# A change to a kernel

A Trainium2 kernel in raw Bass. Each change is traced through the code before it is run; then its result is given, and at the end why.

## The inputs

The reference program's inputs, by name, type and shape:

~~~text
x: float32 [1250, 512]
src: int32 [20000]
dst: int32 [20000]
L0_gnn_W1: float32 [512, 1024]
L0_gnn_att_src1: float32 [4, 256]
L0_gnn_att_dst1: float32 [4, 256]
L0_gnn_b1: float32 [1024]
L0_gnn_W2: float32 [1024, 1024]
L0_gnn_att_src2: float32 [4, 256]
L0_gnn_att_dst2: float32 [4, 256]
L0_gnn_b2: float32 [1024]
L0_gnn_fcW: float32 [1024, 512]
L0_gnn_fcb: float32 [512]
L0_ffn_gate_w: float32 [8, 512]
L0_ffn_gate_b: float32 [8]
L0_ffn_w1: float32 [8, 512, 2048]
L0_ffn_b1: float32 [8, 2048]
L0_ffn_w2: float32 [8, 2048, 512]
L0_ffn_b2: float32 [8, 512]
~~~

## The kernel

This version passes the check below. Parts that the changes do not touch are left out, as marked.

~~~python
import numpy as np
from contextlib import ExitStack
import concourse.bass as bass
from concourse import mybir
from concourse.bass import ds
N, E = 1250, 20000
D, HEADS, HID, C1 = 512, 4, 256, 1024
NE, TOPK, FF = 8, 2, 2048
CAP = int(1.2 * N / NE)
SLOPE, EPS_LN, EPS_SM = 0.2, 1e-5, 1e-16
P = 125
NT = N // P
HALF = 5 * P
HX = HID + 1
FCB = (7, 0, 1)
CE = 125
NCH = E // CE
CR = NCH // 2
GC = 4
NG = NCH // GC
CAPP = 188
TS = CAPP // 2
SLOTS = NE * CAPP
ROW = D + 4
PARTS = 3 * NE
BIG = 2.0 ** 64
BATCHES = ((0, 5), (5, 8), (8, NT))
NO_SLOT = SLOTS
FM = FF // 128
KD = D // 128
KC = C1 // 128
MASKED = 1e30
CNT_W = 512
ATTS = 5
RING = 5
SMALL = 1980
SIDE = 5 * 512
SIDES = 8 * HEADS + 2
def program(nc, x, src, dst, W1, as1, ad1, b1, W2, as2, ad2, b2, fcW, fcb,
            gate_w, gate_b, w1, mb1, w2, mb2, out):
    dt, ALU, ACT, AX = mybir.dt, mybir.AluOpType, mybir.ActivationFunctionType, mybir.AxisListType
    f32, bf16, f16, i32, i16 = dt.float32, dt.bfloat16, dt.float16, dt.int32, dt.int16
    xg = nc.dram_tensor("xg", [SLOTS, ROW], f32, kind="Internal").ap()
    with ExitStack() as ctx:
        def sb(name, shape, d=f32):
            return ctx.enter_context(nc.sbuf_tensor(name, shape, d))
        def sem(name):
            return ctx.enter_context(nc.semaphore(name))
# ... lines 49 to 52 left out
        def view(area, at, n, d=f32):
            size = {f32: 1, i32: 1}.get(d, 2)
            cols = -(-n // size)
            v = area[:, at:at + cols]
            return (v if d == f32 else v.bitcast(d))[:, 0:n], at + cols
# ... lines 58 to 80 left out
        CT, _ = view(areaC, 0, NT * N, i16)
        mask, _ = view(areaC, NT * N // 2, NT * N, bf16)
        CT = CT.rearrange("p (t n) -> p t n", t=NT)
# ... lines 84 to 99 left out
        part, a = view(areaC, a, NT * NE, bf16)
        cnt, a = view(areaC, a, 3 * 2 * NT)
        prob, wm, rank8 = [v.rearrange("p (t e) -> p t e", t=NT) for v in (prob, wm, rank8)]
        part = part.rearrange("p (t e) -> p t e", t=NT)
        oh2 = oh2.rearrange("p (k t a e) -> p k t a e", k=2, t=NT, a=3)
        wm3 = wm3.rearrange("p (t a e) -> p t a e", t=NT, a=3)
        cnt = cnt.rearrange("p (a k t) -> p a k t", a=3, k=2)
        assert a <= NT * N
        cmp1 = cmp1.rearrange("p (t a b) -> p t a b", t=NT, a=NE)
# ... lines 109 to 113 left out
        WSZ = KD * FF
# ... lines 115 to 118 left out
        xgT = areaB[:, WSZ:WSZ + 2 * KD * CAPP].rearrange("p (b k n) -> p b k n", b=2, k=KD)
        work = sb("work", [128, (4 + RING) * HALF + 5 * HX + 512])
        att_bc = work[:, 0:2 * C1].rearrange("p (a c) -> p a c", a=2)
        watt = work[:, 2 * C1:(2 + ATTS) * C1].rearrange("p (a c) -> p a c", a=ATTS)
        ring = work[:, 0:(4 + RING) * HALF].rearrange("p (r n) -> p r n", r=4 + RING)
        rbc = [[ring[:, 0], ring[:, 1]], [ring[:, 2], ring[:, 3]]]
        pring = ring[:, 4:4 + RING]
        osum = work[:, (4 + RING) * HALF:(4 + RING) * HALF + 5 * HX].rearrange("p (t c) -> p t c", t=5)
        a = 4 * C1
        gmm, a = view(work, a, 2)
        gdiag, a = view(work, a, 2 * NG)
        gup, a = view(work, a, NG)
        gdn, a = view(work, a, NG)
        hit, a = view(work, a, NG)
        hit2, a = view(work, a, NG)
        hitv, a = view(work, a, 2 * NG)
        zrow, a = view(work, a, ROW)
        gdiag = gdiag.rearrange("p (a g) -> p a g", a=2)
        hitv = hitv.rearrange("p (a g) -> p a g", a=2)
        prod = work[:, (4 + RING) * HALF + 5 * HX:]
        junkb = work[:, (4 + RING) * HALF:(4 + RING) * HALF + N].bitcast(bf16).rearrange("p (b n) -> p b n", b=2)
        x2 = work[:, 0:NT * D].rearrange("p (t d) -> p t d", t=NT)
        identF = sb("identF", [128, 128])
        identB = sb("identB", [128, 128], bf16)
        byhead = sb("byhead", [PARTS, N])
        rowsA = byhead[0:8, :]
        rows3 = sb("rows3", [PARTS, N], bf16)
        sel = sb("sel", [PARTS, 9, P], bf16)
        xr = areaA[:, WSZ:WSZ + 2 * 2 * ROW].rearrange("p (b t d) -> p b t d", b=2, t=2)
        er = work[:, NT * D:NT * D + 2 * 2 * D].rearrange("p (b t d) -> p b t d", b=2, t=2)
        yT = areaC[:, WSZ + FM * CAPP:WSZ + FM * CAPP + 2 * CAPP].rearrange("p (b n) -> p b n", b=2)
        junk = work[:, NT * D:NT * D + N].bitcast(bf16).rearrange("p (b n) -> p b n", b=2)
        junk2 = work[:, NT * D + N:NT * D + N + P].bitcast(bf16).rearrange("p (b n) -> p b n", b=2)
        small = sb("small", [128, SMALL])
        s = 0
        def sm(n, d=f32):
            nonlocal s
            v, s = view(small, s, n, d)
            return v
        wa = [sm(KD * 8).rearrange("p (k r) -> p k r", k=KD), sm(KC * 8).rearrange("p (k r) -> p k r", k=KC)]
        asd = sm(NT * 8).rearrange("p (t r) -> p t r", t=NT)
        as02 = sm(NT * 4).rearrange("p (t r) -> p t r", t=NT)
        mx = sm(NT * 4).rearrange("p (t r) -> p t r", t=NT)
        mlk = sm(NT * 4).rearrange("p (t r) -> p t r", t=NT)
        rr = sm(NT * 8).rearrange("p (t r) -> p t r", t=NT)
        stat = sm(NT * 6).rearrange("p (t r) -> p t r", t=NT)
        nmean = sm(NT)
# ... lines 166 to 170 left out
        b1cols = sm(128)
        vcols = sm(48)
        gwT = sm(KD * NE).rearrange("p (k e) -> p k e", k=KD)
        gb_bc = sm(NE)
        ones = sm(128)
        tlo = sm(1)
        thi = sm(1)
        bnd = sm(4)
        tri10 = sm(NT)
        bndI = sm(NT, i32)
        red = sm(NT)
        red2 = sm(NT)
        eiota = sm(NE)
        lowE = sm(NE * NE).rearrange("p (a b) -> p a b", a=NE)
        lowP = sm(P)
        g2 = sm(2 * NT).rearrange("p (k t) -> p k t", k=2)
        e2 = sm(2 * NT).rearrange("p (k t) -> p k t", k=2)
        keep = sm(2 * NT).rearrange("p (k t) -> p k t", k=2)
        g2big = sm(2 * NT).rearrange("p (k t) -> p k t", k=2)
        idxI = sm(4, i32).rearrange("p (b t) -> p b t", b=2)
        cols3 = sm(NT * PARTS).rearrange("p (t a r) -> p t a r", t=NT, a=3)
        colsB = sm(NT * 8, bf16).rearrange("p (t r) -> p t r", t=NT)
        gate = sm(8).rearrange("p (b t) -> p b t", b=4)
        slotI = sm(2 * NT, i32).rearrange("p (k t) -> p k t", k=2)
        assert s <= SMALL, s
        vrow = areaA[:, 9400:9400 + 128]
        vrow2 = areaA[:, 9528:9528 + 128]
        vrow3 = areaA[:, 9656:9656 + D]
        PS = ctx.enter_context(nc.psum_tensor("PS", [128, 8 * 512], f32))
        def bank(b, n=512, p=128, at=0):
            return PS[0:p, 512 * b + at:512 * b + at + n]
        (l_edge, l_grp, l_x, l_W1, l_att0, l_att1, l_W2, l_fcW, l_v1, l_v2, l_v3, l_fcb, l_gb, l_zero,
         l_outs) = [sem("l_" + n) for n in
                    "edge grp x W1 att0 att1 W2 fcW v1 v2 v3 fcb gb zero outs".split()]
        l_xr = [sem("l_x0"), sem("l_x1")]
        (pool_const, edge_f, grp_f, edge_T, edge_cols, g_bc, g_cols, g_rows, g_ready, v_T, v_cols) = [
            sem(n) for n in ("pool_const edge_f grp_f edge_T edge_cols g_bc g_cols g_rows g_ready v_T v_cols").split()]
        var_eps, std, xn_ready, xn_T, xnT_ready = [sem(n) for n in "var_eps std xn_ready xn_T xnT_ready".split()]
        oh_ready, oh_free, c_done, ctmp_ready, mask_ready, c_T, ct_ready = [
            sem(n) for n in "oh_ready oh_free c_done ctmp_ready mask_ready c_T ct_ready".split()]
        watt_ready, watt_used, wa_ready = [sem(n) for n in "watt_ready watt_used wa_ready".split()]
        rows_mm, rows_ready, cols_T, cols_ready, mbc, m_tile, h_mm, h_ready, r_cols, r_T, rowsR_ready = [
            sem(n) for n in
            "rows_mm rows_ready cols_T cols_ready mbc m_tile h_mm h_ready r_cols r_T rowsR_ready".split()]
        sel_cur, sel_used, side_mm, side_out, low_ready, top_ready, exp_ready, p_ready, p_used, sums, o_dve, \
            o_act, o_norm = [sem(n) for n in
                             "sel_cur sel_used side_mm side_out low_ready top_ready exp_ready p_ready p_used "
                             "sums o_dve o_act o_norm".split()]
        fc_mm, x2b, x2_ready, xr_used = [sem(n) for n in "fc_mm x2b x2_ready xr_used".split()]
        var2, std2, xn2_ready, xn2_T, xn2T_ready, lg_mm, lg_sub, lg_exp = [
            sem(n) for n in "var2 std2 xn2_ready xn2_T xn2T_ready lg_mm lg_sub lg_exp".split()]
        routed, rt_T, rt_rows, cnt_mm, cnt_used, slots_ready, scat = [
            sem(n) for n in "routed rt_T rt_rows cnt_mm cnt_used slots_ready scat".split()]
        w1_in = [sem("w1_in0"), sem("w1_in1")]
        w2_in = [sem("w2_in0"), sem("w2_in1")]
        xr_in = [sem("xr_in0"), sem("xr_in1")]
        xg_T, xgT_ready, up_mm, up_ready, dn_mm, y_ready, y_T, er_ready = [
            sem(n) for n in "xg_T xgT_ready up_mm up_ready dn_mm y_ready y_T er_ready".split()]
        er_out = sem("er_out")
        er_in = [sem("er_in0"), sem("er_in1")]
        er_zero, idx_ready, meta_step, gate_ready, s_eps, s_inv = [
            sem(n) for n in "er_zero idx_ready meta_step gate_ready s_eps s_inv".split()]
        settled = sem("settled")
        zeros_ready, wide_ready, ln_ready, xc_ready = [
            sem(n) for n in "zeros_ready wide_ready ln_ready xc_ready".split()]
        CONST = {n: i + 1 for i, n in enumerate("ones tlo thi gup gdn tri10 iotaN eiota lowE lowP sel hx number".split())}
        dve_step, act_step, pool_step = sem("dve_step"), sem("act_step"), sem("pool_step")
        class Steps:
            def __init__(self, eng, sm_):
                self.eng, self.sem, self.n = eng, sm_, 0
            def link(self, ins):
                ins.then_inc(self.sem, 1)
                self.n = self.n + 1
                self.eng.wait_ge(self.sem, self.n)
        def groups_of(eng, t):
            v = eng.value_load(bndI[0:1, ds(t, 1)], min_val=0, max_val=CNT_W * 64 * NG - 1)
            lo = v & (CNT_W - 1)
            return lo, lo + ((v // CNT_W) & 63), v // (CNT_W * 64) - lo
        def settle(eng):
            eng.sem_inc(settled, 1)
# ... lines 251 to 288 left out
            def load_rows(e, par):
                sp.dma_start(xr[0:TS, par, :, :],
                             xg[ds(e * CAPP, CAPP), :].rearrange("(t p) d -> p t d", p=TS)).then_inc(xr_in[par], 16)
# ... lines 292 to 296 left out
                    e = q * 2 + par
                    sp.wait_ge(gate_ready, e + 1)
                    settle(sp)
                    sp.wait_ge(xg_T, 2 * e + 2)
                    settle(sp)
                    load_rows(e + 2, par)
                    sp.wait_ge(up_mm, FM * e + FM)
                    sp.dma_start(w1s[par][:, :, :], w1_v[ds(e + 2, 1)].rearrange("a p k c -> p (a k) c")).then_inc(w1_in[par], 16)
                    sp.wait_ge(dn_mm, 4 * e + 4)
                    sp.dma_start(w2s[par][:, :, :], w2_v[ds(e + 2, 1)].rearrange("a p k c -> p (a k) c")).then_inc(w2_in[par], 16)
        @block.gpsimd
        def _(pool):
            st = Steps(pool, pool_step)
            g = nc.gpsimd
            st.link(g.memset(identF[:], 0.0))
            st.link(g.affine_select(out=identF[:], in_=identF[:], compare_op=ALU.not_equal, fill=1.0, base=0,
                                    pattern=[[-1, 128]], channel_multiplier=1))
            g.memset(maskedC[:], MASKED)
            g.memset(ones[:], 1.0).then_inc(pool_const, 1)
            g.iota(tlo[0:NT, :], pattern=[[0, 1]], base=0, channel_multiplier=P,
                   allow_small_or_imprecise_dtypes=True).then_inc(pool_const, 1)
            g.iota(thi[0:NT, :], pattern=[[0, 1]], base=P - 1, channel_multiplier=P,
                   allow_small_or_imprecise_dtypes=True).then_inc(pool_const, 1)
            g.iota(gup[0:NT, :], pattern=[[1, NG]], base=1, channel_multiplier=0,
                   allow_small_or_imprecise_dtypes=True).then_inc(pool_const, 1)
            g.iota(gdn[0:NT, :], pattern=[[-1, NG]], base=NG, channel_multiplier=0,
                   allow_small_or_imprecise_dtypes=True).then_inc(pool_const, 1)
            st.link(g.memset(tri10[0:NT, :], 1.0))
            g.affine_select(out=tri10[0:NT, :], in_=tri10[0:NT, :], compare_op=ALU.is_gt, fill=0.0, base=0,
                            pattern=[[1, NT]], channel_multiplier=-1).then_inc(pool_const, 1)
            g.iota(iotaN[:, :], pattern=[[1, N]], base=0, channel_multiplier=0,
                   allow_small_or_imprecise_dtypes=True).then_inc(pool_const, 1)
            pool.wait_ge(pool_const, CONST["iotaN"])
            g.memset(zrow[:, :], 0.0).then_inc(zeros_ready, 1)
            for i, av in enumerate((as1, ad1)):
                pool.dma_start(att_bc[:, i, :], av.rearrange("(a h) c -> a (h c)", a=1).to_broadcast([128, C1]))\
                    .then_inc(l_att0, 16)
            g.iota(eiota[:, :], pattern=[[1, NE]], base=0, channel_multiplier=0,
                   allow_small_or_imprecise_dtypes=True).then_inc(pool_const, 1)
            st.link(g.memset(lowE[:, :, :], 1.0))
            g.affine_select(out=lowE[:, :, :], in_=lowE[:, :, :], compare_op=ALU.is_gt, fill=0.0, base=0,
                            pattern=[[1, NE], [-1, NE]], channel_multiplier=0).then_inc(pool_const, 1)
            st.link(g.memset(lowP[:, :], 1.0))
            g.affine_select(out=lowP[:, :], in_=lowP[:, :], compare_op=ALU.is_gt, fill=0.0, base=0,
                            pattern=[[-1, P]], channel_multiplier=1).then_inc(pool_const, 1)
            st.link(g.memset(sel[:, :, :], 0.0))
# ... lines 343 to 361 left out
            def products(k):
                for q in range(4):
                    i, c = q // 2, q % 2
                    pool.wait_ge(watt_used, 2 * KD + 4 * k + q)
                    settle(pool)
                    g.tensor_tensor(out=prod, in0=W2s[:, ds(k, 1), 512 * c:512 * c + 512].rearrange("p a n -> p (a n)"),
                                    in1=att2[:, i, 512 * c:512 * c + 512], op=ALU.mult).then_inc(watt_ready, 1)
# ... lines 369 to 384 left out
            pool.wait_ge(l_zero, 32)
            for n, (t0, t1) in enumerate(BATCHES):
                pool.wait_ge(slots_ready, n + 1)
                for t in range(t0, t1):
                    for k in range(2):
                        g.indirect_dma_start(out=xg, out_offset=bass.IndirectOffsetOnAxis(ap=slotI[0:P, k, t:t + 1], axis=0),
# ... lines 391 to 395 left out
            def add_rows(e, par, first):
                pool.wait_ge(idx_ready, e + 1)
                if not first:
                    pool.wait_ge(er_out, e * 32)
                settle(pool)
# ... lines 401 to 417 left out
        def _(act):
            sc = nc.scalar
            def counts_out(t, par, first):
                act.wait_ge(c_done, t + 1)
                if not first:
                    act.wait_ge(c_T, 3 * t - 3)
                settle(act)
                sc.activation(mask[0:P, ds(t, 1), :].rearrange("p a n -> p (a n)"), PS[0:P, 1536 * par:1536 * par + N],
                              ACT.Relu, scale=-MASKED, bias=maskedC[0:P, :]).then_inc(mask_ready, 1)
                sc.activation(ctmp[0:P, par, :], PS[0:P, 1536 * par:1536 * par + N], ACT.Copy).then_inc(ctmp_ready, 1)
            def counts_T_out(t, par):
                for q in range(3):
                    b = (4, 4, 2)[q]
                    act.wait_ge(c_T, 3 * t + q + 1)
                    sc.activation(CT[0:P, 4 * q:4 * q + b, ds(t * P, P)],
                                  bank(6 + q % 2, b * P, P).rearrange("p (b n) -> p b n", b=b),
                                  ACT.Copy).then_inc(ct_ready, 1)
            act.wait_ge(var_eps, 1)
            sc.activation(sd[0:P, :], sd[0:P, :], ACT.Sqrt).then_inc(std, 1)
            act.wait_ge(ln_ready, 1)
            for t in range(NT):
                sc.activation(xs[0:P, t, :], xs[0:P, t, :], ACT.Identity, bias=nmean[0:P, t:t + 1]).then_inc(xc_ready, 1)
            for t in range(NT):
                act.wait_ge(xc_ready, t + 1)
                sc.activation(xs[0:P, t, :], xs[0:P, t, :], ACT.Copy, scale=rstd[0:P, t:t + 1]).then_inc(xn_ready, 1)
            counts_out(0, 0, True)
            counts_out(1, 1, True)
# ... lines 445 to 454 left out
            def layer(l):
                def h_out(l_, t, c):
                    n = 2 * NT * l_ + 2 * t + c
                    act.wait_ge(h_mm, n + 1)
                    if n == 0:
                        act.wait_ge(pool_const, CONST["hx"])
                    sc.activation(hx[0:P, t, 2 * c:2 * c + 2, 0:HID],
                                  bank(7 - c, 512, P).rearrange("p (h n) -> p h n", h=2), ACT.Copy).then_inc(h_ready, 1)
                if l:
                    h_out(1, 0, 1)
                act.wait_ge(rows_mm, l + 1)
                sc.activation(rowsA, PS[0:8, 0:N], ACT.Copy).then_inc(rows_ready, 1)
                def parts_out(n_):
                    act.wait_ge(r_T, n_)
                    for q in range(3):
                        n = (500, 500, 250)[q]
                        sc.activation(rows3[:, 500 * q:500 * q + n], bank(q, n, PARTS), ACT.Copy).then_inc(rowsR_ready, 1)
                if l == 0:
                    h_out(0, 0, 0)
# ... lines 474 to 489 left out
                bcol = vcols[:, 32 + 8 * l:40 + 8 * l]
                def side(n, kind, half, h, base=SIDE):
                    act.wait_ge(side_mm, n + 1)
                    settle(act)
                    if kind < 2:
                        ins = sc.activation(rbc[half][kind][0:P, :], PS[0:P, base:base + HALF], ACT.Copy)
                    else:
                        src_ = PS[:, base:base + 640].rearrange("p (t n) -> p t n", t=5)[:, :, 0:P]
                        k = 2 * h + kind - 2
                        dst_ = featT[:, ds(k, 1), HALF * half:HALF * half + HALF].rearrange("p a (t n) -> p (a t) n", t=5)
                        ins = sc.activation(dst_, src_, ACT.Relu, bias=bcol[:, ds(k, 1)])
                    ins.then_inc(side_out, 1)
                s0 = SIDES * l
                def sums_out(b, u, first):
                    if not first:
                        act.wait_ge(side_mm, s0 + 4 * u)
                    for it in (1, 3):
                        act.wait_ge(sums, b * 5 - 4 + it)
                        sc.activation(osum[0:P, it, :], bank(it, HX, P), ACT.Copy).then_inc(o_act, 1)
                def half_body(h, half, first, second=False):
                    u = 2 * h + half
                    b = 2 * HEADS * l + u
                    act.wait_ge(side_out, s0 + (2 if first else 4 if second else 4 * u - 2))
                    for j in range(NT + 1):
                        if j < NT:
                            if j < RING - 1 and not (first and l == 0):
                                act.wait_ge(p_used, (b - 1) * (NT - 1) + j + NT - RING + 1)
                            elif j == RING - 1 and not (first and l == 0):
                                act.wait_ge(sums, b * 5)
                            elif j >= RING:
                                act.wait_ge(p_used, b * (NT - 1) + j - RING + 1)
                            settle(act)
                            sc.activation(pring[0:P, j % RING, :], rbc[half][1][0:P, :], ACT.Identity,
                                          bias=as02[0:P, j, ds(h, 1)]).then_inc(low_ready, 1)
                        if j >= 1:
                            act.wait_ge(top_ready, b * NT + j)
                            sc.activation(pring[0:P, (j - 1) % RING, :], pring[0:P, (j - 1) % RING, :],
                                          ACT.Exp).then_inc(exp_ready, 1)
                        if first and j in (2, 4):
                            h_out(l, NT - 1, j // 2 - 1)
                        if j == 2 and not first:
                            sums_out(b, u, second)
                        if j in (4, 6):
                            side(s0 + 4 * u + (j - 4) // 2 + (2 if first else 0), (j - 4) // 2, 1 - half, h)
                        if j == 8 and l == 0 and not first:
                            act.wait_ge(watt_used, 2 * KD + 4 * u + 4)
                            settle(act)
                        if j in (8, 10) and not first:
                            side(s0 + 4 * u + j // 2 - 2, j // 2 - 2, 1 - half, h - 1 + half)
                if l == 0:
                    act.wait_ge(watt_used, 2 * KD)
# ... lines 541 to 556 left out
            for t in range(NT):
                act.wait_ge(var2, t + 1)
                sc.activation(sd[0:P, t:t + 1], sd[0:P, t:t + 1], ACT.Sqrt).then_inc(std2, 1)
                if t >= 1:
                    tokens_T_out = t - 1
                    act.wait_ge(xn2_T, t)
                    sc.activation(xn2T[:, (t - 1) % 2, :, :],
                                  bank(2 + (t - 1) % 2, KD * P).rearrange("p (k n) -> p k n", k=KD),
                                  ACT.Copy).then_inc(xn2T_ready, 1)
            act.wait_ge(xn2_T, NT)
            sc.activation(xn2T[:, (NT - 1) % 2, :, :],
                          bank(2 + (NT - 1) % 2, KD * P).rearrange("p (k n) -> p k n", k=KD),
                          ACT.Copy).then_inc(xn2T_ready, 1)
            act.wait_ge(lg_sub, 1)
            sc.activation(prob[0:P, :, :], prob[0:P, :, :], ACT.Exp).then_inc(lg_exp, 1)
            act.wait_ge(rt_T, 1)
            for q in range(3):
                n = (500, 500, 250)[q]
                sc.activation(wmT[0:PARTS, 500 * q:500 * q + n], bank(q, n, PARTS), ACT.Copy).then_inc(rt_rows, 1)
            for k in range(2):
                act.wait_ge(rt_T, 2 + k)
                for q in range(3):
                    n = (500, 500, 250)[q]
                    sc.activation(ohT[0:PARTS, k, 500 * q:500 * q + n], bank(3 * (1 - k) + q, n, PARTS),
                                  ACT.Copy).then_inc(rt_rows, 1)
            def expert(e, par):
                for q in range(2):
                    act.wait_ge(xg_T, 2 * e + q + 1)
                    sc.activation(xgT[:, par, 2 * q:2 * q + 2, :],
                                  bank(q, 2 * CAPP).rearrange("p (k n) -> p k n", k=2), ACT.Copy).then_inc(xgT_ready, 1)
                for m in range(FM):
                    act.wait_ge(up_mm, e * FM + m + 1)
                    settle(act)
                    sc.activation(hT[:, m, :], bank(2 + m % 2, CAPP), ACT.Gelu,
                                  bias=b1cols[:, ds(e * FM + m, 1)]).then_inc(up_ready, 1)
            with act.Fori(0, NE // 2) as q:
                for par in range(2):
                    expert(q * 2 + par, par)
        @block.vector
        def _(dve):
            v = nc.vector
            st = Steps(dve, dve_step)
            v.memset(wideI[:, :], 0.0).then_inc(wide_ready, 1)
            dve.wait_ge(wide_ready, 1)
# ... lines 601 to 607 left out
            v.tensor_reduce(out=gmm[0:NG, 0:1], in_=grpF[0:NG, :], axis=AX.X, op=ALU.min)
            st.link(v.tensor_reduce(out=gmm[0:NG, 1:2], in_=grpF[0:NG, :], axis=AX.X, op=ALU.max))
            dve.wait_ge(pool_const, CONST["gdn"])
            v.tensor_scalar(gdiag[0:NG, 0, :], identF[0:NG, 0:NG], gmm[0:NG, 0:1], None, ALU.mult)
# ... lines 612 to 619 left out
            st.link(v.tensor_tensor(out=hitv[0:NT, 1, :], in0=hit[0:NT, :], in1=gdn[0:NT, :], op=ALU.mult))
            v.tensor_reduce(out=bnd[0:NT, 1:2], in_=hitv[0:NT, 0, :], axis=AX.X, op=ALU.max)
            st.link(v.tensor_reduce(out=bnd[0:NT, 0:1], in_=hitv[0:NT, 1, :], axis=AX.X, op=ALU.max))
            v.tensor_scalar(bnd[0:NT, 0:1], bnd[0:NT, 0:1], -1.0, float(NG), ALU.mult, ALU.add)
            st.link(v.tensor_scalar(bnd[0:NT, 1:2], bnd[0:NT, 1:2], 1.0, None, ALU.max))
            st.link(v.tensor_scalar(bnd[0:NT, 3:4], bnd[0:NT, 1:2], -1.0, None, ALU.add))
            st.link(v.tensor_tensor(out=bnd[0:NT, 0:1], in0=bnd[0:NT, 0:1], in1=bnd[0:NT, 3:4], op=ALU.min))
            st.link(v.tensor_tensor(out=bnd[0:NT, 2:3], in0=bnd[0:NT, 1:2], in1=bnd[0:NT, 0:1], op=ALU.subtract))
            st.link(v.tensor_scalar(bnd[0:NT, 3:4], bnd[0:NT, 0:1], 64.0, None, ALU.mult))
            st.link(v.tensor_tensor(out=bnd[0:NT, 3:4], in0=bnd[0:NT, 3:4], in1=bnd[0:NT, 2:3], op=ALU.add))
            v.tensor_scalar(bnd[0:NT, 3:4], bnd[0:NT, 3:4], float(CNT_W), None, ALU.mult).then_inc(g_rows, 1)
            dve.wait_ge(g_rows, 2)
            v.tensor_copy(bndI[0:1, :], bank(1, NT, 1, 256)).then_inc(g_ready, 1)
            dve.wait_ge(pool_const, CONST["iotaN"])
            dve.wait_ge(g_ready, 1)
            def onehots(t):
                lo, hi, shift = groups_of(dve, t)
                with dve.Fori(lo, hi) as r:
                    g = nc.s_assert_within(r + shift, 0, NG - 1)
                    for k in range(GC):
                        dve.wait_ge(oh_free, r * GC + k + 1)
                        v.tensor_scalar(ohD[0:CE, k, 0:P], iotaN[0:CE, ds(t * P, P)],
                                        edgeT[0:CE, ds(g * GC + (NCH + k), 1)], None, ALU.is_equal)
                        v.tensor_scalar(ohS[0:CE, k, :], iotaN[0:CE, :],
                                        edgeT[0:CE, ds(g * GC + k, 1)], None, ALU.is_equal).then_inc(oh_ready, 1)
            def att2_sums(k, q):
                i, c = q // 2, q % 2
                dve.wait_ge(watt_ready, 2 * KD + 4 * k + q + 1)
                v.tensor_reduce(out=wa[1][:, ds(k, 1), 4 * i + 2 * c:4 * i + 2 * c + 2],
                                in_=prod.rearrange("p (h c) -> p h c", h=2).unsqueeze(1), axis=AX.X,
                                op=ALU.add).then_inc(watt_used, 1)
            def att_sums(n):
                dve.wait_ge(watt_ready, n + 1)
                v.tensor_reduce(out=wa[0][:, n // 2, 4 * (n % 2):4 * (n % 2) + 4],
                                in_=watt[:, n % ATTS, :].rearrange("p (h c) -> p h c", h=HEADS),
                                axis=AX.X, op=ALU.add).then_inc(watt_used, 1)
# ... lines 656 to 678 left out
            def layer(l):
# ... lines 680 to 683 left out
                def in_parts():
                    for i in range(2):
                        st.link(v.tensor_copy(colsB[0:P], rr[0:P]))
                        v.tensor_copy(cols3[0:P, :, i, :], colsB[0:P])
                        st.link(v.tensor_tensor(out=rr[0:P], in0=rr[0:P], in1=colsB[0:P], op=ALU.subtract))
                    v.tensor_copy(cols3[0:P, :, 2, :], rr[0:P]).then_inc(r_cols, 1)
# ... lines 690 to 714 left out
                s0 = SIDES * l
                def weights(b, j, half):
                    dve.wait_ge(exp_ready, b * NT + j + 1)
                    p = pring[0:P, j % RING, :]
                    v.tensor_tensor(out=p, in0=p, in1=CT[0:P, j, HALF * half:HALF * half + HALF],
                                    op=ALU.mult).then_inc(p_ready, 1)
                def sums_out(b, u, first):
                    if not first:
                        dve.wait_ge(side_mm, s0 + 4 * u)
                    for it in (0, 2, 4):
                        dve.wait_ge(sums, b * 5 - 4 + it)
                        v.tensor_copy(osum[0:P, it, :], bank(it, HX, P)).then_inc(o_dve, 1)
                def divide(b):
                    dve.wait_ge(o_dve, 3 * b)
                    dve.wait_ge(o_act, 2 * b)
                    v.tensor_scalar(rsum[0:P, 0, :], osum[0:P, :, HID], EPS_SM, None, ALU.add).then_inc(s_eps, 1)
                    dve.wait_ge(s_eps, b)
                    v.reciprocal(rsum[0:P, 1, :], rsum[0:P, 0, :]).then_inc(s_inv, 1)
                    dve.wait_ge(s_inv, b)
                    v.tensor_tensor(out=osum[0:P, :, 0:HID], in0=osum[0:P, :, 0:HID],
                                    in1=rsum[0:P, 1, :].unsqueeze(2).to_broadcast([P, 5, HID]), op=ALU.mult).then_inc(o_norm, 1)
                def half_body(h, half, first, second=False):
                    u = 2 * h + half
                    b = 2 * HEADS * l + u
                    dve.wait_ge(side_out, s0 + (2 if first else 4 if second else 4 * u - 2))
                    for j in range(NT + 1):
                        if j < NT:
                            dve.wait_ge(low_ready, b * NT + j + 1)
                            p = pring[0:P, j % RING, :]
                            v.scalar_tensor_tensor(out=p, in0=rbc[half][0][0:P, :], scalar=asd[0:P, j, ds(h, 1)], in1=p,
                                                   op0=ALU.add, op1=ALU.max).then_inc(top_ready, 1)
                        if j >= 1:
                            weights(b, j - 1, half)
                        if j == 2 and not first:
                            sums_out(b, u, second)
                        if j == 4 and not first:
                            divide(b)
                        if l == 0 and 4 <= j < 8:
                            att2_sums(u, j - 4)
                half_body(0, 0, True)
# ... lines 755 to 777 left out
            def over_tiles(col):
                return col.unsqueeze(1).to_broadcast([P, NT, NE])
            def over_experts(col):
                return col.unsqueeze(2).to_broadcast([P, NT, NE])
            st.link(v.tensor_tensor(out=pr, in0=bank(4, NT * NE, P).rearrange("p (t e) -> p t e", t=NT),
                                    in1=over_tiles(gb_bc[0:P, :]), op=ALU.add))
            st.link(v.tensor_reduce(out=red[0:P, :], in_=pr, axis=AX.X, op=ALU.max))
            v.tensor_tensor(out=pr, in0=pr, in1=over_experts(red[0:P, :]), op=ALU.subtract).then_inc(lg_sub, 1)
            dve.wait_ge(lg_exp, 1)
# ... lines 787 to 793 left out
            dve.wait_ge(pool_const, CONST["lowP"])
            v.tensor_tensor(out=c1v, in0=pf, in1=pe_, op=ALU.is_gt)
            st.link(v.tensor_tensor(out=c2v, in0=pf, in1=pe_, op=ALU.is_equal))
            st.link(v.tensor_tensor(out=c2v, in0=c2v, in1=low_, op=ALU.mult))
# ... lines 798 to 800 left out
            for k in range(2):
                ins = v.tensor_scalar(oh2[0:P, k, :, :, :], rk.unsqueeze(2).to_broadcast([P, NT, 3, NE]), float(k), None,
                                      ALU.is_equal)
            st.link(ins)
            st.link(v.tensor_scalar(rk, rk, float(TOPK), None, ALU.is_lt))
            w_, pt = wm[0:P, :, :], part[0:P, :, :]
            st.link(v.tensor_tensor(out=w_, in0=pr, in1=rk, op=ALU.mult))
            st.link(v.tensor_scalar(rk, rk, -1.0, None, ALU.add))
            st.link(v.tensor_tensor(out=w_, in0=w_, in1=rk, op=ALU.add))
            st.link(v.tensor_scalar(w_, w_, BIG, None, ALU.mult))
            for k in range(2):
                st.link(v.tensor_copy(pt, w_))
                v.tensor_copy(wm3[0:P, :, k, :], pt)
                st.link(v.tensor_tensor(out=w_, in0=w_, in1=pt, op=ALU.subtract))
            v.tensor_copy(wm3[0:P, :, 2, :], w_).then_inc(routed, 1)
            for k in range(2):
                tmp = cmp1[0:P, :, 0, :] if k == 0 else cmp1[0:P, :, 1, :]
                tmp2 = cmp2[0:P, :, 0, :] if k == 0 else cmp2[0:P, :, 1, :]
                v.tensor_tensor(out=tmp, in0=oh2[0:P, k, :, 0, :], in1=pr, op=ALU.mult)
                st.link(v.tensor_tensor(out=tmp2, in0=oh2[0:P, k, :, 0, :], in1=over_tiles(eiota[0:P, :]), op=ALU.mult))
                v.tensor_reduce(out=g2[0:P, k, :], in_=tmp, axis=AX.X, op=ALU.add)
                st.link(v.tensor_reduce(out=e2[0:P, k, :], in_=tmp2, axis=AX.X, op=ALU.add))
            v.tensor_scalar(g2big[0:P, :, :], g2[0:P, :, :], BIG, None, ALU.mult)
            dve.wait_ge(pool_const, CONST["number"])
            v.tensor_copy(xn2[0:P, :, D + 1], g2[0:P, 0, :])
            v.tensor_copy(xn2[0:P, :, D + 2], g2[0:P, 1, :])
            v.tensor_copy(xn2[0:P, :, D + 3], e2[0:P, 0, :])
            def slots(t0, t1):
                dve.wait_ge(cnt_used, 2 * t1)
                c = [cnt[0:P, a_, :, t0:t1] for a_ in range(3)]
                kp, ee = keep[0:P, :, t0:t1], e2[0:P, :, t0:t1]
                st.link(v.tensor_tensor(out=c[0], in0=c[0], in1=c[1], op=ALU.add))
                st.link(v.tensor_tensor(out=c[0], in0=c[0], in1=c[2], op=ALU.add))
                v.tensor_scalar(kp, c[0], float(CAP), None, ALU.is_lt)
                st.link(v.tensor_scalar(ee, ee, float(CAPP), float(-NO_SLOT), ALU.mult, ALU.add))
                st.link(v.tensor_tensor(out=c[0], in0=c[0], in1=ee, op=ALU.add))
                st.link(v.tensor_tensor(out=c[0], in0=c[0], in1=kp, op=ALU.mult))
                v.tensor_scalar(slotI[0:P, :, t0:t1], c[0], float(NO_SLOT), None, ALU.add).then_inc(slots_ready, 1)
            st.link(v.memset(cnt[0:P, :, :, :], 0.0))
            for i in range(2 * NT):
                t, k = i // 2, i % 2
                if i >= 2:
                    dve.wait_ge(cnt_used, i - 1)
                dve.wait_ge(cnt_mm, i + 1)
                row = PS[0:P, 1536 * (i % 2):1536 * (i % 2) + N]
                own = g2big[0:P, k, t:t + 1]
                if t:
                    v.tensor_scalar(junk[0:P, i % 2, 0:P * t], row[:, 0:P * t], own, None, ALU.is_ge, ALU.add,
                                    accum_out=cnt[0:P, 0, k, t:t + 1])
                v.tensor_scalar(junk[0:P, i % 2, P * t:N], row[:, P * t:N], own, None, ALU.is_gt, ALU.add,
                                accum_out=cnt[0:P, 1, k, t:t + 1])
                v.scalar_tensor_tensor(out=junk2[0:P, i % 2, :], in0=row[:, P * t:P * t + P], scalar=own, in1=lowP[0:P, :],
                                       op0=ALU.is_equal, op1=ALU.mult,
                                       accum_out=cnt[0:P, 2, k, t:t + 1]).then_inc(cnt_used, 1)
                if (t + 1) in [t1 for _, t1 in BATCHES] and k == 1:
                    slots(*BATCHES[[t1 for _, t1 in BATCHES].index(t + 1)])
            def expert(e, par, q, first):
                dve.wait_ge(xr_in[par], q * 16 + 16)
                last = xr[0:TS, par, :, :]
                v.tensor_scalar(idxI[0:TS, par, :], last[:, :, D], -1.0, float(N), ALU.mult, ALU.add).then_inc(idx_ready, 1)
                v.tensor_scalar(gate[0:TS, 2, :], last[:, :, D + 3], eiota[0:TS, ds(e, 1)], None,
                                ALU.is_equal).then_inc(meta_step, 1)
                dve.wait_ge(meta_step, 3 * e + 1)
                v.tensor_scalar(gate[0:TS, 3, :], gate[0:TS, 2, :], 0.0, None, ALU.is_equal)
                v.tensor_tensor(out=gate[0:TS, 2, :], in0=gate[0:TS, 2, :], in1=last[:, :, D + 1], op=ALU.mult).then_inc(meta_step, 1)
                dve.wait_ge(meta_step, 3 * e + 2)
                v.tensor_tensor(out=gate[0:TS, 3, :], in0=gate[0:TS, 3, :], in1=last[:, :, D + 2], op=ALU.mult).then_inc(meta_step, 1)
                dve.wait_ge(meta_step, 3 * e + 3)
                v.tensor_tensor(out=gate[0:TS, par, :], in0=gate[0:TS, 2, :], in1=gate[0:TS, 3, :],
                                op=ALU.add).then_inc(gate_ready, 1)
                for d in range(KD):
                    dve.wait_ge(dn_mm, e * KD + d + 1)
                    if not (first and par == 0 and d < 2):
                        dve.wait_ge(y_T, e * KD + d - 1)
                    v.tensor_scalar(yT[:, d % 2, :], bank(4 + d % 2, CAPP), vcols[:, ds(e * KD + d, 1)], None,
                                    ALU.add).then_inc(y_ready, 1)
                    if d == 1:
                        dve.wait_ge(gate_ready, e + 1)
                        dve.wait_ge(er_in[par], q * 32 + 32)
                    if d >= 1:
                        rows_out(e, par, d - 1)
                rows_out(e, par, KD - 1)
            def rows_out(e, par, d):
                dve.wait_ge(y_T, e * KD + d + 1)
                for t in range(2):
                    o = er[0:TS, par, t, 128 * d:128 * d + 128]
                    ins = v.scalar_tensor_tensor(out=o, in0=bank(6 + d % 2, 128, TS, 128 * t), scalar=gate[0:TS, par, t:t + 1],
                                                 in1=o, op0=ALU.mult, op1=ALU.add)
                ins.then_inc(er_ready, 1)
# ... lines 890 to 895 left out
        def _(pe):
# ... lines 897 to 899 left out
            def transpose(o, i_, n, k=None):
                return te.transpose(o, i_, identF[0:n, 0:n])
# ... lines 902 to 916 left out
            COLS = ((0, 512), (512, 1024), (1024, N))
            def counts(t, par, first):
                if not first:
                    pe.wait_ge(ctmp_ready, t - 1)
                lo, hi, _ = groups_of(pe, t)
# ... lines 922 to 935 left out
            def counts_T(t, par, first=False):
                pe.wait_ge(ctmp_ready, t + 1)
                for q in range(3):
                    if q == 2:
                        pe.wait_ge(ct_ready, 3 * t + 1)
                    elif q == 0 and not first:
                        pe.wait_ge(ct_ready, 3 * t)
                    for b in range((4, 4, 2)[q]):
                        j = 4 * q + b
                        ins = transpose(bank(6 + q % 2, P, P, P * b), ctmp[0:P, par, P * j:P * j + P], P)
                    ins.then_inc(c_T, 1)
# ... lines 947 to 972 left out
            def layer(l):
                K = (KD, KC)[l]
                F = (xnT, featT)[l]
# ... lines 976 to 981 left out
                def h_part(l_, t, c):
                    n = 2 * NT * l_ + 2 * t + c
                    if n >= 2:
                        pe.wait_ge(h_ready, n - 1)
                    Kh, Fh, Wh = (KD, KC)[l_], (xnT, featT)[l_], (W1s, W2s)[l_]
                    for k in range(Kh):
                        ins = te.matmul(bank(7 - c, 512, P), Fh[:, k, P * t:P * t + P], Wh[:, k, 512 * c:512 * c + 512],
                                        start=k == 0, stop=k == Kh - 1)
                    ins.then_inc(h_mm, 1)
# ... lines 991 to 1005 left out
                def spread(h):
                    if h >= 2:
                        pe.wait_ge(m_tile, (HEADS * l + h - 1) * NT)
                    for c, (a0, a1) in enumerate(COLS):
                        ins = te.matmul(bank(3 * (h % 2) + c, a1 - a0, P), sel[:, h, :], rows3[:, a0:a1], start=True, stop=True)
                    ins.then_inc(mbc, 1)
                def parts_T(n):
                    pe.wait_ge(r_cols, n)
                    for t in range(NT):
                        ins = transpose(bank(t // 4, P, PARTS, P * (t % 4)), cols3[0:P, t, :, :].rearrange("p a r -> p (a r)"), P)
                    ins.then_inc(r_T, 1)
# ... lines 1017 to 1046 left out
                s0 = SIDES * l
                def side(n, kind, half, h, first=False, base=SIDE):
                    if not first:
                        pe.wait_ge(side_out, n)
# ... lines 1051 to 1056 left out
                    else:
# ... lines 1058 to 1060 left out
                        ins.then_inc(side_mm, 1)
                def half_body(h, half, first, second=False):
                    u = 2 * h + half
                    b = 2 * HEADS * l + u
                    for j in range(NT):
# ... lines 1066 to 1079 left out
                        if j in (0, 2):
                            n = s0 + 4 * u + j // 2 + (2 if first else 0)
                            side(n, j // 2, 1 - half, h + half)
                        if j in (4, 6) and not first:
                            if j == 4:
                                pe.wait_ge(o_norm, b)
                            side(s0 + 4 * u + j // 2, j // 2, 1 - half, h)
                side(s0, 0, 0, 0, True, 1536)
                side(s0 + 1, 1, 0, 0, True, 512)
# ... lines 1089 to 1116 left out
            def fc(t):
                if t >= 3:
                    pe.wait_ge(var2, t - 2)
                for k in range(KC):
                    ins = te.matmul(bank(FCB[t % 3], D, P), featT[:, k, P * t:P * t + P], fcWs[:, k, :], start=k == 0, stop=k == KC - 1)
                ins.then_inc(fc_mm, 1)
# ... lines 1123 to 1125 left out
            def tokens_T(t):
                pe.wait_ge(xn2_ready, t + 1)
                if t >= 2:
                    pe.wait_ge(xn2T_ready, t - 1)
                for k in range(KD):
                    ins = transpose(bank(2 + t % 2, P, 128, P * k), xn2[0:P, t, 128 * k:128 * k + 128], P)
                ins.then_inc(xn2_T, 1)
            def logits(t):
                pe.wait_ge(xn2T_ready, t + 1)
                for k in range(KD):
                    ins = te.matmul(bank(4, NE, P, NE * t), xn2T[:, t % 2, k, :], gwT[:, k, :], start=k == 0, stop=k == KD - 1)
                ins.then_inc(lg_mm, 1)
# ... lines 1138 to 1143 left out
                    tokens_T(t - 1)
            tokens_T(NT - 1)
            logits(NT - 2)
            logits(NT - 1)
            pe.wait_ge(routed, 1)
            for k in range(3):
                src_ = wm3[0:P] if k == 0 else oh2[0:P, k - 1]
                if k == 2:
                    pe.wait_ge(rt_rows, 3)
                for t in range(NT):
                    ins = transpose(bank(3 * (k % 2) + t // 4, P, PARTS, P * (t % 4)),
                                    src_[:, t, :, :].rearrange("p a e -> p (a e)"), P)
                ins.then_inc(rt_T, 1)
            pe.wait_ge(rt_rows, 9)
            for i in range(2 * NT):
                t, k = i // 2, i % 2
                if i >= 2:
                    pe.wait_ge(cnt_used, i - 1)
                for c, (a0, a1) in enumerate(COLS):
                    ins = te.matmul(bank(3 * (i % 2) + c, a1 - a0, P), ohT[0:PARTS, k, P * t:P * t + P], wmT[0:PARTS, a0:a1],
                                    start=True, stop=True)
                ins.then_inc(cnt_mm, 1)
            pe.wait_ge(cnt_used, 2 * NT)
            def expert(e, par, q, first):
                pe.wait_ge(xr_in[par], q * 16 + 16)
                for b in range(2):
                    if not (first and par == 0):
                        pe.wait_ge(xgT_ready, 2 * e - 1 + b)
                    for k in (2 * b, 2 * b + 1):
                        for t in range(2):
                            ins = transpose(bank(b, TS, 128, CAPP * (k % 2) + TS * t), xr[0:TS, par, t, 128 * k:128 * k + 128], TS)
                    ins.then_inc(xg_T, 1)
                pe.wait_ge(xgT_ready, 2 * e + 2)
                pe.wait_ge(w1_in[par], q * 16 + 16)
                for m in range(FM):
                    if not (first and par == 0 and m < 2):
                        pe.wait_ge(up_ready, e * FM + m - 1)
                    for k in range(KD):
                        ins = te.matmul(bank(2 + m % 2, CAPP), w1s[par][:, k, 128 * m:128 * m + 128], xgT[:, par, k, :],
                                        start=k == 0, stop=k == KD - 1)
                    ins.then_inc(up_mm, 1)
                pe.wait_ge(w2_in[par], q * 16 + 16)
                for d in range(KD):
                    if not (first and par == 0 and d < 2):
                        pe.wait_ge(y_ready, e * KD + d - 1)
                    for m in range(FM):
                        if d == 0:
                            pe.wait_ge(up_ready, e * FM + m + 1)
                        ins = te.matmul(bank(4 + d % 2, CAPP), w2s[par][:, m, 128 * d:128 * d + 128], hT[:, m, :],
                                        start=m == 0, stop=m == FM - 1)
                    ins.then_inc(dn_mm, 1)
                    if d >= 1:
                        y_rows(e, par, d - 1, first)
                y_rows(e, par, KD - 1, first)
            def y_rows(e, par, d, first):
                pe.wait_ge(y_ready, e * KD + d + 1)
                if not (first and par == 0 and d < 2):
                    pe.wait_ge(er_ready, e * KD + d - 1)
                for t in range(2):
                    ins = te.transpose(bank(6 + d % 2, 128, TS, 128 * t), yT[:, d % 2, TS * t:TS * t + TS], identF[:, :])
                ins.then_inc(y_T, 1)
# ... lines 1205 to 1209 left out
_INS = ["x", "src", "dst", "L0_gnn_W1", "L0_gnn_att_src1", "L0_gnn_att_dst1", "L0_gnn_b1", "L0_gnn_W2",
        "L0_gnn_att_src2", "L0_gnn_att_dst2", "L0_gnn_b2", "L0_gnn_fcW", "L0_gnn_fcb", "L0_ffn_gate_w",
        "L0_ffn_gate_b", "L0_ffn_w1", "L0_ffn_b1", "L0_ffn_w2", "L0_ffn_b2"]
def kernel(**inputs):
    import concourse.bacc as _bacc
    from concourse.bass_utils import run_bass_kernel_spmd as _run
    nc = _bacc.Bacc("TRN2", target_bir_lowering=False, num_devices=1)
    arrays, args = {}, []
    for name in _INS:
        a = np.ascontiguousarray(inputs[name])
        arrays["in_" + name] = a
        args.append(nc.dram_tensor("in_" + name, a.shape, mybir.dt.from_np(a.dtype), kind="ExternalInput").ap())
    args.append(nc.dram_tensor("out_x", (N, D), mybir.dt.float32, kind="ExternalOutput").ap())
    program(nc, *args)
    return _run(nc, [arrays], core_ids=[0]).results[0]["out_x"]
~~~

## The check

Each version is built for the chip and then run in the instruction-level simulator with its race detector on. The run must end, and the outputs must be finite and agree with the reference within bounds. A version can fail by a data race, a semaphore race, a deadlock, NaN or inf, wrong values, a read of memory that it has not written, or a refusal by the build. The simulator fills memory that was never written with NaN and refuses most reads of bytes that still belong to an earlier tile.

## Change 1, to the kernel above

~~~diff
--- before.py
+++ after.py
@@ -24,6 +24,7 @@
 ROW = D + 4
 PARTS = 3 * NE
 BIG = 2.0 ** 64
+ACT_FROM = 2
 BATCHES = ((0, 5), (5, 8), (8, NT))
 NO_SLOT = SLOTS
 FM = FF // 128
@@ -144,6 +145,7 @@
         rowsA = byhead[0:8, :]
         rows3 = sb("rows3", [PARTS, N], bf16)
         sel = sb("sel", [PARTS, 9, P], bf16)
+        signs = work[:, NT * D + N + P:NT * D + N + P + N // 2].bitcast(bf16)
         xr = areaA[:, WSZ:WSZ + 2 * 2 * ROW].rearrange("p (b t d) -> p b t d", b=2, t=2)
         er = work[:, NT * D:NT * D + 2 * 2 * D].rearrange("p (b t d) -> p b t d", b=2, t=2)
         yT = areaC[:, WSZ + FM * CAPP:WSZ + FM * CAPP + 2 * CAPP].rearrange("p (b n) -> p b n", b=2)
@@ -186,6 +188,8 @@
         g2 = sm(2 * NT).rearrange("p (k t) -> p k t", k=2)
         e2 = sm(2 * NT).rearrange("p (k t) -> p k t", k=2)
         keep = sm(2 * NT).rearrange("p (k t) -> p k t", k=2)
+        g2neg = sm(NT)
+        half = sm(2)
         g2big = sm(2 * NT).rearrange("p (k t) -> p k t", k=2)
         idxI = sm(4, i32).rearrange("p (b t) -> p b t", b=2)
         cols3 = sm(NT * PARTS).rearrange("p (t a r) -> p t a r", t=NT, a=3)
@@ -228,6 +232,8 @@
             sem(n) for n in "xg_T xgT_ready up_mm up_ready dn_mm y_ready y_T er_ready".split()]
         er_out = sem("er_out")
         er_in = [sem("er_in0"), sem("er_in1")]
+        g2_ready = sem("g2_ready")
+        cnt_act, sg_ready = sem("cnt_act"), sem("sg_ready")
         er_zero, idx_ready, meta_step, gate_ready, s_eps, s_inv = [
             sem(n) for n in "er_zero idx_ready meta_step gate_ready s_eps s_inv".split()]
         settled = sem("settled")
@@ -312,6 +318,8 @@
             st.link(g.affine_select(out=identF[:], in_=identF[:], compare_op=ALU.not_equal, fill=1.0, base=0,
                                     pattern=[[-1, 128]], channel_multiplier=1))
             g.memset(maskedC[:], MASKED)
+            g.memset(half[:, 0:1], 0.5)
+            g.memset(half[:, 1:2], -0.5)
             g.memset(ones[:], 1.0).then_inc(pool_const, 1)
             g.iota(tlo[0:NT, :], pattern=[[0, 1]], base=0, channel_multiplier=P,
                    allow_small_or_imprecise_dtypes=True).then_inc(pool_const, 1)
@@ -579,6 +587,17 @@
                     n = (500, 500, 250)[q]
                     sc.activation(ohT[0:PARTS, k, 500 * q:500 * q + n], bank(3 * (1 - k) + q, n, PARTS),
                                   ACT.Copy).then_inc(rt_rows, 1)
+            act.wait_ge(g2_ready, 1)
+            for t in range(ACT_FROM, NT):
+                act.wait_ge(cnt_mm, 2 * t + 2)
+                if t > ACT_FROM:
+                    act.wait_ge(cnt_act, t - ACT_FROM)
+                sc.activation(signs[0:P, :], PS[0:P, 1536:1536 + N], ACT.Sign, bias=g2neg[0:P, t:t + 1]).then_inc(sg_ready, 1)
+                act.wait_ge(sg_ready, t - ACT_FROM + 1)
+                sc.activation(signs[0:P, 0:P * t], signs[0:P, 0:P * t], ACT.Sign, bias=half[0:P, 0:1],
+                              accum_out=cnt[0:P, 0, 1, t:t + 1])
+                sc.activation(signs[0:P, P * t:N], signs[0:P, P * t:N], ACT.Sign, bias=half[0:P, 1:2],
+                              accum_out=cnt[0:P, 1, 1, t:t + 1]).then_inc(cnt_act, 1)
             def expert(e, par):
                 for q in range(2):
                     act.wait_ge(xg_T, 2 * e + q + 1)
@@ -821,6 +840,7 @@
                 v.tensor_reduce(out=g2[0:P, k, :], in_=tmp, axis=AX.X, op=ALU.add)
                 st.link(v.tensor_reduce(out=e2[0:P, k, :], in_=tmp2, axis=AX.X, op=ALU.add))
             v.tensor_scalar(g2big[0:P, :, :], g2[0:P, :, :], BIG, None, ALU.mult)
+            v.tensor_scalar(g2neg[0:P, :], g2[0:P, 1, :], -BIG, None, ALU.mult)
             dve.wait_ge(pool_const, CONST["number"])
             v.tensor_copy(xn2[0:P, :, D + 1], g2[0:P, 0, :])
             v.tensor_copy(xn2[0:P, :, D + 2], g2[0:P, 1, :])
@@ -829,14 +849,20 @@
                 dve.wait_ge(cnt_used, 2 * t1)
                 c = [cnt[0:P, a_, :, t0:t1] for a_ in range(3)]
                 kp, ee = keep[0:P, :, t0:t1], e2[0:P, :, t0:t1]
+                if t1 > ACT_FROM:
+                    dve.wait_ge(cnt_act, t1 - ACT_FROM)
                 st.link(v.tensor_tensor(out=c[0], in0=c[0], in1=c[1], op=ALU.add))
+                if t1 > ACT_FROM:
+                    ca = cnt[0:P, 0, 1, max(t0, ACT_FROM):t1]
+                    st.link(v.tensor_scalar(ca, ca, float(N), 0.5, ALU.add, ALU.mult))
                 st.link(v.tensor_tensor(out=c[0], in0=c[0], in1=c[2], op=ALU.add))
                 v.tensor_scalar(kp, c[0], float(CAP), None, ALU.is_lt)
                 st.link(v.tensor_scalar(ee, ee, float(CAPP), float(-NO_SLOT), ALU.mult, ALU.add))
                 st.link(v.tensor_tensor(out=c[0], in0=c[0], in1=ee, op=ALU.add))
                 st.link(v.tensor_tensor(out=c[0], in0=c[0], in1=kp, op=ALU.mult))
                 v.tensor_scalar(slotI[0:P, :, t0:t1], c[0], float(NO_SLOT), None, ALU.add).then_inc(slots_ready, 1)
-            st.link(v.memset(cnt[0:P, :, :, :], 0.0))
+            v.memset(cnt[0:P, :, :, :], 0.0).then_inc(g2_ready, 1)
+            dve.wait_ge(g2_ready, 1)
             for i in range(2 * NT):
                 t, k = i // 2, i % 2
                 if i >= 2:
@@ -844,11 +870,13 @@
                 dve.wait_ge(cnt_mm, i + 1)
                 row = PS[0:P, 1536 * (i % 2):1536 * (i % 2) + N]
                 own = g2big[0:P, k, t:t + 1]
-                if t:
+                act_does = k == 1 and t >= ACT_FROM
+                if t and not act_does:
                     v.tensor_scalar(junk[0:P, i % 2, 0:P * t], row[:, 0:P * t], own, None, ALU.is_ge, ALU.add,
                                     accum_out=cnt[0:P, 0, k, t:t + 1])
-                v.tensor_scalar(junk[0:P, i % 2, P * t:N], row[:, P * t:N], own, None, ALU.is_gt, ALU.add,
-                                accum_out=cnt[0:P, 1, k, t:t + 1])
+                if not act_does:
+                    v.tensor_scalar(junk[0:P, i % 2, P * t:N], row[:, P * t:N], own, None, ALU.is_gt, ALU.add,
+                                    accum_out=cnt[0:P, 1, k, t:t + 1])
                 v.scalar_tensor_tensor(out=junk2[0:P, i % 2, :], in0=row[:, P * t:P * t + P], scalar=own, in1=lowP[0:P, :],
                                        op0=ALU.is_equal, op1=ALU.mult,
                                        accum_out=cnt[0:P, 2, k, t:t + 1]).then_inc(cnt_used, 1)
@@ -1159,6 +1187,8 @@
                 t, k = i // 2, i % 2
                 if i >= 2:
                     pe.wait_ge(cnt_used, i - 1)
+                if k == 1 and t > ACT_FROM:
+                    pe.wait_ge(cnt_act, t - ACT_FROM)
                 for c, (a0, a1) in enumerate(COLS):
                     ins = te.matmul(bank(3 * (i % 2) + c, a1 - a0, P), ohT[0:PARTS, k, P * t:P * t + P], wmT[0:PARTS, a0:a1],
                                     start=True, stop=True)
~~~

### Trace

1. Diff, in order.
   - Constant `ACT_FROM = 2`.
   - View `signs`, N bf16 values in `work`.
   - `g2neg` (10 words) and `half` (2 words) in `small`.
   - Semaphores `g2_ready`, `cnt_act`, `sg_ready`.
   - Two Pool memsets of `half`.
   - An ACT loop for t = 2..9 that reads PS[1536:2786] and writes `signs`, `cnt[.,0,1,t]` and `cnt[.,1,1,t]`.
   - DVE writes `g2neg`.
   - `slots` waits on `cnt_act` and rescales `ca`.
   - The `cnt` memset now signals `g2_ready`.
   - DVE skips two counts for k = 1, t >= 2.
   - PE waits on `cnt_act` before reusing banks 3 to 5.

2. Placement of `signs`. It starts at 5120 + 1250 + 125 = 6495 and ends at 7120. `work` holds 5625 + 1285 + 512 = 7422 words, so it fits. `junk` is 5120..6370 and `junk2` is 6370..6495, both disjoint from it. `x2` ends at 5120. `er` is 5120..7168 and overlaps, as does the dead `osum`/`prod` area.

3. Does a write of `er` meet `signs`? `add_rows` waits `idx_ready >= e + 1`. DVE signals that only after the final `slots(8, 10)`, which waits `cnt_act >= 8`. Eight is the last ACT count, so every access to `signs` is over. The line that zeroes `er` is left out. It already had to follow DVE's use of `junk`, but whether it follows ACT is not printed. Pool's scatter loop waits `slots_ready`, whose third increment also comes after `cnt_act` 8.

4. Do older users of 6495..7120 reach into the new writes? `osum` and `prod` belong to the layers. ACT gets here after `rt_T`, which PE issues after `routed`, which follows the logits and the fc work. The `osum` transposes are consumed by ACT itself through `side_mm`. These chains close it.

5. Space in `small`. The printed `sm` calls add to 1425 words before the change, and lines 166 to 170 are left out. The additions are 12 words. `assert s <= SMALL` with 1980 cannot be totalled from what is printed, so no finding rests on it.

6. The name `half`. It is now a view in `program`. `half_body`, `side` and `weights` take `half` as a parameter, which hides the outer name only inside them. The ACT loop sits outside those functions and sees the view. No printed line rebinds it in the engine function.

7. Who writes `half` before ACT reads it? Pool memsets both columns before `ones`, which increments `pool_const`. Each Q7 core takes its instructions strictly in order, as the Trainium skill's GPSIMD and TensorE pages state, and completion of `ones` needs all eight cores. ACT waits `pool_const` for `hx`, value 12, in the first `h_out`. That closes it.

8. `g2neg`. Its input `g2` for k = 1 is reduced before the linked `e2` reduction. `g2neg` is issued before the `cnt` memset, and `.then_inc(g2_ready, 1)` sits on the memset. DVE is a strict FIFO, and the next op starts after the pipe empties, so an ACT that sees 1 sees both results. The removed `st.link` is replaced by `dve.wait_ge(g2_ready, 1)`, so the first accumulator write still follows the zeroing.

9. ACT loop by hand.
   - t = 2: waits `cnt_mm` 6, which is i = 5, k = 1, in banks 3..5. It writes `signs` and `sg_ready` = 1, waits 1, then makes two in-place passes over 0:250 and 250:1250. `cnt_act` = 1.
   - t = 5: waits `cnt_mm` 12 and `cnt_act` 3; `sg_ready` becomes 4.
   - t = 9: waits `cnt_mm` 20 and `cnt_act` 7; ends with `cnt_act` 8.
   
   The two passes touch disjoint columns, and the next whole write waits for the second of them, behind which the first has finished in a strict FIFO.

10. PE reuse of banks 3..5. At t = 2 no ACT reader precedes. At t = 3, i = 7, it waits `cnt_act` 1 and `cnt_used` 6. At t = 9 it waits `cnt_act` 7. So both readers of the previous k = 1 row are done. Later, expert 0 writes bank 3 at m = 1. PE first waits `xgT_ready` 2, which ACT issues after its counting loop, so t = 9 is covered.

11. Is there a cycle? At t = 4 DVE finishes i = 9 and enters `slots(0, 5)`, waiting `cnt_used` 10 and `cnt_act` 3. ACT's third turn needs `cnt_mm` 10; PE's i = 9 needs `cnt_used` 8 and `cnt_act` 2. All are reachable. For t1 = 8 the value is 6 and for t1 = 10 it is 8; neither asks for a future row.

12. Arithmetic. The first pass gives s in {-1, 0, 1} as the sign of row minus own. sign(s + 0.5) is +1 for >= and -1 otherwise; sign(s - 0.5) is +1 only for >. The lengths add to 1250, so count = (S1 + S2 + 1250) / 2. The code adds c[1] into c[0], then applies `(ca + N) * 0.5`, then adds c[2]. `ca` covers t = 2..4, 5..7 and 8..9 of k = 1 only, exactly the tiles ACT counted. bf16 holds -1, 0 and 1 exactly, and `cnt` is fp32. `g2neg` is the same power-of-two scaling with its sign turned, so equality yields 0 in the single-rounding affine.

13. `cnt` sharing. While DVE runs `slots(0, 5)`, ACT may write t = 5, which is a different column. DVE's own k = 1 column `cnt[.,2,1,t]` is also separate. No bytes coincide.

14. Banks 3..5 at i = 5: DVE's `junk2` op waits `cnt_mm` 6 and reads `row[:, 250:375]`, bank 3. ACT waits the same value and reads bank 3 too. Nothing orders these two reads. The Trainium skill's PSUM page says concurrent ACT and DVE reads of one bank and quadrant raise a collision on the chip. Both are reads, so no bytes are raced over. Whether the simulator's detector flags a pair of reads is not shown by the code. This is a real open exposure.

15. Legality. ACT may read PSUM and write SBUF; a `[P, 1]` bias and an accumulator output are among its operands. `Sign` spans three banks as the existing `mask` read does. DVE keeps a single PSUM input.

16. Weighing. Values, counts and buffers close. The riskiest new access is ACT's read of banks 3..5: against PE's overwrite it is closed by `pe.wait_ge(cnt_act, t - ACT_FROM)`; against DVE's read it stays unordered. If that read pair counts as a bank conflict, the failure is a data race. The unseen total of `small` ranks below it. A check by bytes sees nothing wrong, so the forecast is a pass with notable doubt.

Verdict before the run: it passes the check (chance of passing: 63 in 100).

### Result

The version failed with a data race.

~~~text
PsumBankConflict: PSUM bank conflict (core 0): Activation READ(PS) and the earlier DVE READ(PS) both use PSUM bank 3, partitions 0-31, and nothing orders them: the earlier instruction is DVE instruction #1219 and engine Activation is only synchronized with DVE instructions through #1215.
Prior Instruction I-4211 : DVE TensorScalarPtr wait:S[cnt_mm]>=6 out=[dt.bfloat16@work_set+12865:[[14844, 125], [1, 125]], dt.float32@areaC_set+10879:[[12500, 125], [1, 1]]] in=[dt.float32@PS_set+1786:[[4096, 125], [1, 125]], dt.float32@small_set+1168:[[1980, 125], [1, 1]], dt.float32@small_set+959:[[1980, 125], [1, 125]]] op0=AluOpType.is_equal reverse0=False op1=AluOpType.mult reverse1=False apply_transpose=False is_tensor_scalar_addr=False is_scalar_tensor_tensor=True is_tensor_tensor_scan=False negate_second_output=False  update:S[cnt_used]++1
Current Instruction I-1904 : ACT Activation wait:S[cnt_mm]>=6 out=[dt.bfloat16@work_set+12990:[[14844, 125], [1, 1250]]] in=[dt.float32@PS_set+1536:[[4096, 125], [1, 1250]], dt.float32@small_set+1146:[[1980, 125], [1, 1]], 1, 0] func=ActivationFunctionType.Sign  update:S[sg_ready]++1
~~~

## Trying a fix

Step 14 found this: ACT #I-1904 and DVE #I-4211 both wait `cnt_mm` >= 6 and read bank 3. `wait_ge(cnt_mm, 2 * t + 2)` admits both readers. ACT must instead wait for DVE's release of that row, `cnt_used` >= 2t + 2, in every turn.

~~~diff
--- before.py
+++ after.py
@@ -590,5 +590,5 @@
             act.wait_ge(g2_ready, 1)
             for t in range(ACT_FROM, NT):
-                act.wait_ge(cnt_mm, 2 * t + 2)
+                act.wait_ge(cnt_used, 2 * t + 2)
                 if t > ACT_FROM:
                     act.wait_ge(cnt_act, t - ACT_FROM)
~~~

Row i = 2t + 1 gives `cnt_used` 2t + 2 after DVE's last read, and DVE had waited for that row's matmuls, so ACT stays ordered behind PE. PE's next write to banks 3 to 5 still waits `cnt_act`. No cycle appears: `cnt_used` 10 is signalled before `slots(0, 5)` waits `cnt_act` 3. No space changes. The left-out zeroing of `er` over `signs` remains the main doubt. Chance of passing: 88 in 100.

The patched version passed the check.

The run confirms the order from DVE's last read of a row to ACT's, though not on a chip, where the patched version was not run. The patch cures the fault and gives up the overlap of the first `Sign` pass with DVE's `junk2` op. "ACT must instead wait" is too strong: `dve.wait_ge(sg_ready, t - ACT_FROM + 1)` before that op would order the pair the other way.

## Why change 1 failed

The rule comes from the Trainium skill's PSUM page: no two of TensorE, ScalarE and VectorE may access one bank and 32-partition quadrant at once, reads against reads included. Before the change, DVE alone read these counting rows.

A chip would be exposed too (not run): overlapping ScalarE and VectorE reads raised status 1004 on 20 of 20 executes, and colliding readers mostly get wrong data.

The trace in hindsight. Step 14 left its finding as "a real open exposure", and step 16 then forecast a pass because "A check by bytes sees nothing wrong". The assumption was that a race needs a write to shared bytes. The result shows that the check's data race includes an unordered PSUM bank conflict, and the PSUM page that step 14 itself cited includes reads against reads. With no semaphore between the two readers, that rule was reason enough to forecast a failure. Nothing in the left-out lines was needed.

Step 8 reached a usable result with a weak reason. It treated the emptying of the pipe as making `g2neg` visible, while the Trainium skill's VectorE page says the DRAIN is not a data-visibility fence. The `.then_inc(g2_ready, 1)` sits on the `cnt` memset, several DVE instructions after the `g2neg` write. The message does not concern that place, and the patched version passed with it unchanged.

The word count in step 5 (1425), the offsets in step 2 and the semaphore values in steps 9 to 11 recount correctly.

To carry over. When part of a PSUM row's reading moves from VectorE to ScalarE, look for an order, by one semaphore or a chain of them, between every remaining VectorE access and the new ScalarE read of the same bank and quadrant; a common wait on the matmul does not order two readers. The same holds for any two accesses, reads or writes, by two different engines among TensorE, ScalarE and VectorE.
